# Draining the pipeline at the end: FC2's last chunk of the second-to-last batch deferred, and the final FFN pass reordered across PE, Vector and GpSimd

A Trainium2 kernel in raw Bass, reviewed for correctness before it was run.

## The reference

~~~python
import numpy as np
import jax
import jax.numpy as jnp
def _softmax(x, axis=-1):
    return jax.nn.softmax(x, axis=axis)
def _gelu(x):
    return jax.nn.gelu(x, approximate=True)
def _silu(x):
    return jax.nn.silu(x)
def _sigmoid(x):
    return jax.nn.sigmoid(x)
def _layernorm(x, axis=-1, eps=1e-05):
    m = jnp.mean(x, axis=axis, keepdims=True)
    v = jnp.var(x, axis=axis, keepdims=True)
    return (x - m) / jnp.sqrt(v + eps)
def _scatter_add(tgt, idx, src, axis=0):
    return tgt.at[idx].add(src)
def _segment_sum(src, seg, n):
    return jax.ops.segment_sum(src, seg, n)
kernel_name = 'mk_seq_preln_d1_jaxref_r4_aad26a'
def setup_inputs(seed: int=0):
    np.random.seed(seed)
    _w = jnp.asarray
    def _L0_attn_setup():
        import jax, jax.numpy as jnp
        import numpy as np
        N_HEADS = 16
        CHUNK = 128
        def _phi(x):
            return jax.nn.elu(x) + 1.0
        key = jax.random.key(seed)
        ks = jax.random.split(key, 5)
        d = 256
        scale = (2.0 / (d + d)) ** 0.5
        W = lambda k: jax.random.normal(k, (d, d), jnp.float32) * scale
        return {'x': jax.random.normal(ks[0], (4, 1024, d), jnp.float32), 'Wq': W(ks[1]), 'bq': jnp.zeros((d,), jnp.float32), 'Wk': W(ks[2]), 'bk': jnp.zeros((d,), jnp.float32), 'Wv': W(ks[3]), 'bv': jnp.zeros((d,), jnp.float32), 'Wo': W(ks[4]), 'bo': jnp.zeros((d,), jnp.float32)}
    _L0_attn_in = _L0_attn_setup()
    def _L0_ffn_setup():
        import jax, jax.numpy as jnp
        import numpy as np
        B, S, H, F, G = (8, 512, 256, 1024, 128)
        EPS = 1e-05
        def _dequant(q, scales, g):
            K, N = q.shape
            w = (q.astype(jnp.float32) - 128.0).reshape(K // g, g, N) * scales[:, None, :]
            return w.reshape(K, N)
        key = jax.random.key(seed)
        ks = jax.random.split(key, 8)
        x = jax.random.normal(ks[0], (B, S, H), dtype=jnp.float32)
        ln_gamma = jnp.ones((H,), jnp.float32)
        ln_beta = jnp.zeros((H,), jnp.float32)
        fc1_q = jax.random.randint(ks[1], (H, F), 0, 64, dtype=jnp.int32)
        fc2_q = jax.random.randint(ks[2], (F, H), 0, 64, dtype=jnp.int32)
        fc1_scales = jax.random.uniform(ks[3], (H // G, F), jnp.float32) * 0.02 + 0.001
        fc2_scales = jax.random.uniform(ks[4], (F // G, H), jnp.float32) * 0.02 + 0.001
        fc1_bias = jax.random.normal(ks[5], (F,), jnp.float32) * 0.02
        fc2_bias = jax.random.normal(ks[6], (H,), jnp.float32) * 0.02
        return {'x': x, 'ln_gamma': ln_gamma, 'ln_beta': ln_beta, 'fc1_q': fc1_q, 'fc1_scales': fc1_scales, 'fc1_bias': fc1_bias, 'fc2_q': fc2_q, 'fc2_scales': fc2_scales, 'fc2_bias': fc2_bias}
    _L0_ffn_in = _L0_ffn_setup()
    _d = {'L0_attn_x': _L0_attn_in['x'], 'L0_attn_Wq': _L0_attn_in['Wq'], 'L0_attn_bq': _L0_attn_in['bq'], 'L0_attn_Wk': _L0_attn_in['Wk'], 'L0_attn_bk': _L0_attn_in['bk'], 'L0_attn_Wv': _L0_attn_in['Wv'], 'L0_attn_bv': _L0_attn_in['bv'], 'L0_attn_Wo': _L0_attn_in['Wo'], 'L0_attn_bo': _L0_attn_in['bo'], 'L0_ffn_ln_gamma': _L0_ffn_in['ln_gamma'], 'L0_ffn_ln_beta': _L0_ffn_in['ln_beta'], 'L0_ffn_fc1_q': _L0_ffn_in['fc1_q'], 'L0_ffn_fc1_scales': _L0_ffn_in['fc1_scales'], 'L0_ffn_fc1_bias': _L0_ffn_in['fc1_bias'], 'L0_ffn_fc2_q': _L0_ffn_in['fc2_q'], 'L0_ffn_fc2_scales': _L0_ffn_in['fc2_scales'], 'L0_ffn_fc2_bias': _L0_ffn_in['fc2_bias']}
    _x0 = _d['L0_attn_x']
    _d['L0_attn_x'] = jax.random.normal(jax.random.fold_in(jax.random.key(seed), 1), (32, 512, 256), dtype=_x0.dtype)
    del _x0
    return _d
def reference(L0_attn_x, L0_attn_Wq, L0_attn_bq, L0_attn_Wk, L0_attn_bk, L0_attn_Wv, L0_attn_bv, L0_attn_Wo, L0_attn_bo, L0_ffn_ln_gamma, L0_ffn_ln_beta, L0_ffn_fc1_q, L0_ffn_fc1_scales, L0_ffn_fc1_bias, L0_ffn_fc2_q, L0_ffn_fc2_scales, L0_ffn_fc2_bias):
    def _L0_attn_ref(x, Wq, bq, Wk, bk, Wv, bv, Wo, bo):
        import jax, jax.numpy as jnp
        import numpy as np
        N_HEADS = 16
        CHUNK = 128
        def _phi(x):
            return jax.nn.elu(x) + 1.0
        b, s, dm = x.shape
        h = N_HEADS
        d = dm // h
        def proj(W, bias):
            y = x @ W.T + bias
            return y.reshape(b, s, h, d).transpose(0, 2, 1, 3).reshape(b * h, s, d)
        q = _phi(proj(Wq, bq))
        k = _phi(proj(Wk, bk))
        v = proj(Wv, bv)
        C = CHUNK
        n = s // C
        to_chunks = lambda t: t.reshape(b * h, n, C, d).transpose(1, 0, 2, 3)
        qc, kc, vc = (to_chunks(q), to_chunks(k), to_chunks(v))
        mask = jnp.tril(jnp.ones((C, C), bool))
        def step(carry, inp):
            S, z = carry
            qi, ki, vi = inp
            scores = jnp.einsum('bqd,bkd->bqk', qi, ki)
            scores = jnp.where(mask, scores, jnp.zeros((), scores.dtype))
            num = jnp.einsum('bqk,bkd->bqd', scores, vi) + jnp.einsum('bqd,bde->bqe', qi, S)
            kcum = jnp.cumsum(ki, axis=1) + z[:, None, :]
            den = jnp.sum(qi * kcum, axis=-1, keepdims=True)
            out = num / den
            S2 = S + jnp.einsum('bkd,bke->bde', ki, vi)
            z2 = z + ki.sum(axis=1)
            return ((S2, z2), out)
        init = (jnp.zeros((b * h, d, d), x.dtype), jnp.zeros((b * h, d), x.dtype))
        _, outs = jax.lax.scan(step, init, (qc, kc, vc))
        out = outs.transpose(1, 0, 2, 3).reshape(b, h, s, d).transpose(0, 2, 1, 3).reshape(b, s, dm)
        return out @ Wo.T + bo
    def _L0_ffn_ref(x, ln_gamma, ln_beta, fc1_q, fc1_scales, fc1_bias, fc2_q, fc2_scales, fc2_bias):
        import jax, jax.numpy as jnp
        import numpy as np
        B, S, H, F, G = (8, 512, 256, 1024, 128)
        EPS = 1e-05
        def _dequant(q, scales, g):
            K, N = q.shape
            w = (q.astype(jnp.float32) - 128.0).reshape(K // g, g, N) * scales[:, None, :]
            return w.reshape(K, N)
        residual = x
        mu = jnp.mean(x, axis=-1, keepdims=True)
        var = jnp.mean(jnp.square(x - mu), axis=-1, keepdims=True)
        h = (x - mu) * jax.lax.rsqrt(var + EPS) * ln_gamma + ln_beta
        hf = h.reshape(-1, H)
        w1 = _dequant(fc1_q, fc1_scales, G)
        y = hf @ w1 + fc1_bias
        y = jax.nn.silu(y)
        w2 = _dequant(fc2_q, fc2_scales, G)
        z = y @ w2 + fc2_bias
        return residual + 0.5 * z.reshape(residual.shape)
    x = L0_attn_x
    x = x + _L0_attn_ref(_layernorm(x, axis=-1), L0_attn_Wq, L0_attn_bq, L0_attn_Wk, L0_attn_bk, L0_attn_Wv, L0_attn_bv, L0_attn_Wo, L0_attn_bo)
    x = x + _L0_ffn_ref(_layernorm(x, axis=-1), L0_ffn_ln_gamma, L0_ffn_ln_beta, L0_ffn_fc1_q, L0_ffn_fc1_scales, L0_ffn_fc1_bias, L0_ffn_fc2_q, L0_ffn_fc2_scales, L0_ffn_fc2_bias)
    return x
_drawn_inputs = setup_inputs
def setup_inputs(seed=0):
    import zlib
    import numpy as np
    out = dict(_drawn_inputs(seed))
    spreads = {'L0_attn_bq': (0.0, 0.8),
     'L0_attn_bk': (0.0, 0.8),
     'L0_attn_bv': (0.0, 0.1),
     'L0_attn_bo': (0.0, 0.1),
     'L0_ffn_ln_gamma': (1.0, 0.2),
     'L0_ffn_ln_beta': (0.0, 0.1)}
    factors = {'L0_attn_Wq': 7.211, 'L0_attn_Wk': 3.922, 'L0_ffn_fc1_bias': 8.0, 'L0_ffn_fc2_bias': 8.0}
    for name, (base, spread) in spreads.items():
        noise = np.random.default_rng([zlib.crc32(name.encode()), seed]).standard_normal(out[name].shape)
        drawn = base * np.exp(spread * noise) if base else spread * noise
        out[name] = jnp.asarray(drawn.astype(out[name].dtype))
    for name, factor in factors.items():
        out[name] = (out[name] * factor).astype(out[name].dtype)
    return out
~~~

## The kernel before

This version passed the check below.

Parts that the change does not touch are left out, as marked.

~~~python
from contextlib import ExitStack
import concourse.bass as bass
from concourse import mybir
import numpy as np
F32 = mybir.dt.float32
F32R = mybir.dt.float32r
I32 = mybir.dt.int32
ALU = mybir.AluOpType
ACT = mybir.ActivationFunctionType
P = 128
EPS = 1e-5
class Event:
    def __init__(self, sem, per, step=1, early=0):
        self.sem, self.per, self.step, self.early = sem, per, step, early
    def done(self, instruction):
        return instruction.then_inc(self.sem, self.step)
    def value(self, batch, k):
        return (batch + self.early) * (self.per * self.step) + (k + 1) * self.step
class Waiter:
    def __init__(self, engine, i):
        self.engine, self.i, self.known = engine, i, {}
    def alone(self, event, shift=0, k=None):
        self.need(event, shift, k)
        self.engine.sem_inc(self.idle, 1)
    def need(self, event, shift=0, k=None):
        k = event.per - 1 if k is None else k
        if self.known.get((id(event), shift), -1) >= k:
# ... lines 28 to 32 left out
def build(nc, x, wq_t, bq, wk_t, bk, wv_t, bv, wo_t, bo, gamma, beta, q1, sc1, b1, q2, sc2, b2, out):
    B, S, D = x.shape
    F = q1.shape[1]
    HEADS = 16
    HD = D // HEADS
    C = S // P
    T = D // P
    HT = HEADS // T
    FT = F // P
    HALF = P // 2
    U = C * T
    PAIRS = HT // 2
    ROWS = 6 * HD
    HV = HT // 2
    G1, G2 = sc1.shape[0], sc2.shape[0]
    SLOTS = 4
# ... lines 49 to 51 left out
    with ExitStack() as ctx:
        def sb(name, shape, dtype=F32):
            return ctx.enter_context(nc.sbuf_tensor(name, shape, dtype))
        def bank(name):
            return ctx.enter_context(nc.psum_tensor(name, [P, 512], F32))
        def sem(name):
            return ctx.enter_context(nc.semaphore(name))
# ... lines 59 to 98 left out
        q_hi, q_lo = (tile_[:, :, :].rearrange("p h q -> p (h q)").rearrange("p (t s) -> p t s", t=T) for tile_ in probs)
        s_hi, s_lo = sb("s_hi", [P, FT, S], F32R), sb("s_lo", [P, FT, S], F32R)
        stats1, stats2 = sb("stats1", [P, C, 6]), sb("stats2", [P, C, 6])
        mv1, mv2 = sb("mv1", [P, C, 2]), sb("mv2", [P, C, 2])
# ... lines 103 to 108 left out
        def by_group(ap):
            return ap.rearrange("p (g n) -> p g n", n=D)
        w1_i = [flat(tile_[:, :, :]).bitcast(I32) for tile_ in (res, xb)]
        w2_i = [by_group(flat(silu_f[:, 2 * n:2 * n + 2, :])).bitcast(I32) for n in range(2)]
        sc2_b = [res, x1]
        w2_f = [res, x_hat]
        k_rows, q_rows = (nc.dram_tensor(f"{n}_rows", [T, 2, P, S], F32, kind="Internal").ap() for n in "kq")
        num = [bank(f"num{t}") for t in range(T)]
        state_acc = bank("state_acc")
        sc = [bank(f"sc{r}") for r in range(2)]
        ring = [bank(f"ring{n}") for n in range(3)]
        RING = {"ht0": 0, "v1": 2, "kt1": 1, "f1a": 0, "f1b": 2, "f2a": 1, "f2b": 0, "f3a": 2, "f3b": 1, "rb0": 0,
                "f4a": 2, "f4b": 0, "f5a": 1, "f5b": 2, "rb1": 0, "f6a": 1, "f6b": 0, "f7a": 2, "f7b": 1,
                "xt0": 0, "xt1": 2, "k0": 0, "q0": 1, "z0": 0, "wo0": 2, "z1": 1}
        USES = list(RING)
        NEXT_USES = {"xt0", "xt1", "k0", "q0"}
        BORROWED = {"v0": state_acc, "kt0": state_acc, "ht1": num[0], "f0a": num[0], "f0b": num[1], "wo1": num[0]}
        FFN_USES = {"ht0", "ht1", "z0", "z1"} | {f"f{j}{ab}" for j in range(FT) for ab in "ab"}
        SCORES = {(0, 0): 0, (0, 1): 1, (1, 0): 0, (1, 1): 1, (2, 0): 0, (2, 1): 1, (3, 0): 0, (3, 1): 2,
                  (4, 0): 1, (4, 1): 0, (5, 0): 2, (5, 1): 1, (6, 0): 0, (6, 1): 2, (7, 0): 1, (7, 1): 0}
        STEPS = list(SCORES)
        def score_bank(u, r):
            return (*sc, state_acc)[SCORES[u, r]]
        def score_before(u, r):
            earlier = [s for s in STEPS[:STEPS.index((u, r))] if SCORES[s] == SCORES[u, r]]
            return earlier[-1] if earlier else None
        def qk_bank(is_q, m):
            return sc[is_q] if m else ring_bank("kq"[is_q] + "0")
        state = k_tok[:, :, :].rearrange("p c (a x) -> p (c a) x", a=2)
        def state_sums(t):
            return state_acc[:, t * (C - 1) * 32:(t + 1) * (C - 1) * 32]
        def den_tok(t):
            return num[1][:, 2 * P:4 * P].rearrange("p (x g h) -> p g x h", x=2, h=32)[:, 2 * t:2 * t + 2, :, 0:HT]
        TAIL = ((num[0], num[1]), (state_acc, ring[0]), (ring[1], ring[2]))
        def ffn_bank(j, t, A):
            return ring_bank(f"f{j}{'ab'[t]}") if A else TAIL[j % 3][t]
        def z_bank(n, A):
            return ring_bank(f"z{n}") if A else sc[n]
        def ring_bank(use):
            return BORROWED[use] if use in BORROWED else ring[RING[use]]
        def ev(name, per, **more):
            return Event(sem(name), per, **more)
        load = ev("load", 1, step=16)
        ln1_st = ev("ln1_st", 1)
        ln1_mv = ev("ln1_mv", 1)
        ln1_ve = ev("ln1_ve", 1)
        ln1_r = ev("ln1_r", 1)
        xhat = ev("xhat", 1)
        e_xb = ev("e_xb", 1)
        xt_pe, xt_h, xt_l = ev("xt_pe", T), ev("xt_h", T), ev("xt_l", T)
        qk_pe, qk_exp, qk_clip, phi = ev("qk_pe", 2 * T), ev("qk_exp", 2 * T), ev("qk_clip", 2 * T), ev("phi", 2 * T)
        v_pe, v_sb = ev("v_pe", C // 2), ev("v_sb", C)
# ... lines 161 to 171 left out
        den_pe, den_sb, den_tr, rden, rspread, rb_pe, rb_sb = ev("den_pe", 1), ev("den_sb", 1), ev("den_tr", 1), ev("rden", 1), ev("rspread", 1), ev("rb_pe", T), ev("rb_sb", T)
        attn, at_h, at_l = ev("attn", T), ev("at_h", T), ev("at_l", T)
        wo_pe, e_x1 = ev("wo_pe", C // 2), ev("e_x1", C // 2)
        ln2_st, ln2_mv, ln2_ve, ln2_r = ev("ln2_st", 1), ev("ln2_mv", 1), ev("ln2_ve", 1), ev("ln2_r", 1)
# ... lines 176 to 178 left out
        F_ = dict(early=1)
        res_m, e_res = ev("res_m", 1, **F_), ev("e_res", 1, **F_)
        ht_pe, ht_h, ht_l = ev("ht_pe", T, **F_), ev("ht_h", T, **F_), ev("ht_l", T, **F_)
        f_pe = ev("f_pe", T * FT, **F_)
        f_a, f_b = ev("f_a", FT, **F_), ev("f_b", FT, **F_)
        silu, sh, sl = ev("silu", FT, **F_), ev("sh", FT, **F_), ev("sl", FT, **F_)
        z_pe, e_out = ev("z_pe", C // 2, **F_), ev("e_out", C // 2, **F_)
        store = ev("store", 2, step=16, **F_)
# ... lines 187 to 191 left out
        LAST_READ = {
# ... lines 193 to 198 left out
        def free_bank(w, use, present):
# ... lines 200 to 222 left out
            while m > n - 1 - len(USES):
# ... lines 224 to 232 left out
                m -= 1
        def pe_split3(e, target, pairs, ready=None):
            n = 0
            for t, ((lh, ll), (rh, rl)) in enumerate(pairs):
                if ready:
                    ready(t)
                for a, b in ((lh, rh), (lh, rl), (ll, rh)):
                    last = e.matmul(target, a, b, start=(n == 0), stop=(n == 3 * len(pairs) - 1))
                    n += 1
            return last
        def pe_projection(e, w, n, m, s, present):
            if m:
                w.need(masked["kq".index(n)], s - 1)
            else:
                free_bank(w, n + "0", present)
            cols = slice(m * P, (m + 1) * P)
# ... lines 249 to 251 left out
        def pe_tokens(e, w, n, lhs, use, present, event):
            free_bank(w, use, present)
            for h in range(2):
                toks = slice((2 * int(use[-1]) + h) * P, (2 * int(use[-1]) + h + 1) * P)
                last = pe_split3(e, ring_bank(use)[:, h * D:(h + 1) * D], [
                    ((lhs[0][:, t, toks], lhs[1][:, t, toks]), (w_hi[n][:, t, :], w_lo[n][:, t, :])) for t in range(T)])
            event.done(last)
        def pe_transposes(e, w, src, t, use, present, event, chunk_ready=None):
            free_bank(w, use, present)
            for c in range(C):
                if chunk_ready:
                    chunk_ready(c)
                last = e.transpose(ring_bank(use)[:, c * P:(c + 1) * P], src[:, c, t * P:(t + 1) * P], ident[:, :])
            event.done(last)
        def pe_iteration(e, i, A, Fn, N, N2, preparation=None, bias_products=None, first=False):
            w = Waiter(e, i)
            present = {u for u in USES if (Fn if u in FFN_USES else N if u in NEXT_USES else A)}
            def x_transposes():
                w.need(xhat, 1)
                for t in range(T):
                    pe_transposes(e, w, x_hat, t, f"xt{t}", present, xt_pe)
            def ffn_in():
                for t in range(T):
                    pe_transposes(e, w, hn2, t, f"ht{t}", present, ht_pe, lambda c: w.need(e_hn2, -1, c))
            def fc1(j):
                if not Fn:
                    return
                w.need(ht_l, -1)
                cols = slice(j * P, (j + 1) * P)
                for t in range(T):
                    if A or j == 0:
                        free_bank(w, f"f{j}{'ab'[t]}", present)
                    elif j == 1:
                        w.need(masked[1], -1)
                    elif j == 2:
                        w.need(e_out, -2)
                    else:
                        w.need(f_b, -1, j - 3)
                    bank_ = ffn_bank(j, t, A)
                    e.matmul(bank_[:, :], w1_q[:, t, cols], gt_hi[:, t, :], start=True, stop=False)
                    f_pe.done(e.matmul(bank_[:, :], w1_q[:, t, cols], gt_lo[:, t, :], start=False, stop=True))
            def fc2(c):
                if not Fn:
                    return
                w.need(sh, -1)
                w.need(sl, -1)
                n, h = divmod(c, 2)
                if h == 0:
                    free_bank(w, f"z{n}", present)
                toks = slice(c * P, (c + 1) * P)
                last = pe_split3(e, ring_bank(f"z{n}")[:, h * D:(h + 1) * D], [
                    ((s_hi[:, j, toks], s_lo[:, j, toks]), (w2_hi[:, j, :], w2_lo[:, j, :])) for j in range(FT)])
                if h:
                    z_pe.done(last)
            def fc2_group(j):
                w.need(sh, -1, j)
                w.need(sl, -1, j)
                if j == 0:
                    for r in range(2):
                        w.need(masked[r], -1)
                for c in range(C):
                    n, h = divmod(c, 2)
                    toks = slice(c * P, (c + 1) * P)
                    z = z_bank(n, A)[:, h * D:(h + 1) * D]
                    e.matmul(z, s_hi[:, j, toks], w2_hi[:, j, :], start=(j == 0 and h == 0), stop=False,
                             skip_group_check=True)
                    e.matmul(z, s_hi[:, j, toks], w2_lo[:, j, :], start=False, stop=False, skip_group_check=True)
                    last = e.matmul(z, s_lo[:, j, toks], w2_hi[:, j, :], start=False, stop=(j == FT - 1),
                                    skip_group_check=True)
                    if j == FT - 1 and h:
                        z_pe.done(last)
            def k_transposes(n):
                w.need(phi, 0, 2)
                free_bank(w, f"kt{n}", present)
                for h in range(2):
                    for t in range(T):
                        c = 2 * n + h
                        last = e.transpose(ring_bank(f"kt{n}")[:, (h * T + t) * P:(h * T + t + 1) * P],
                                           phi_k[:, t, c * P:(c + 1) * P], ident[:, :])
                kt_pe.done(last)
            def scores(u):
                t, c = divmod(u, C)
                if c == 0:
                    w.need(k_in[t], 0)
                    w.need(q_in[t], 0)
                toks = slice(c * P, (c + 1) * P)
                for r in range(2):
                    if u == 0:
                        w.need(phi, 0, 2 + r)
                    before = score_before(u, r)
                    if before:
                        w.need(masked[before[1]], 0, before[0])
                    elif score_bank(u, r) is state_acc:
                        w.need(snap, 0)
                    for n in range(2):
                        pair = 2 * r + n
                        last = e.matmul(score_bank(u, r)[:, 2 * n * P:2 * (n + 1) * P], k_stack[:, t, pair, toks],
                                        q_stack[:, t, pair, :, toks], start=True, stop=True)
                sc_pe.done(last)
            def from_state(u):
                t, c = divmod(u, C)
                if c:
                    w.need(snap, 0, t)
                    last = e.matmul(num[t][:, c * P:(c + 1) * P], state[:, t * (C - 1) + c - 1, :],
                                    phi_q[:, t, c * P:(c + 1) * P], start=False, stop=False, skip_group_check=True)
                    if c == C - 1:
                        num_pe.done(last)
# ... lines 359 to 372 left out
            def values(u):
# ... lines 374 to 388 left out
                av_pe.done(last)
            def denominators(shift):
                w.need(qkcum, shift)
                if A and shift:
                    w.need(attn, 0)
                for t in range(T):
                    for half in range(2):
                        g = 2 * t + half
                        last = e.matmul(num[1][32 * g:32 * g + 32, 0:2 * P], head_one[:, :],
                                        qk[:, t, 2 * P * half:2 * P * (half + 1)], start=True, stop=True,
                                        skip_group_check=True)
                den_pe.done(last)
            def denominators_back(shift):
                w.need(den_sb, shift)
                for x in range(2):
                    last = e.transpose(num[1][:, (2 + x) * P:(3 + x) * P], den_rows[:, x * P:(x + 1) * P], ident[:, :])
                den_tr.done(last)
            def spread_reciprocals(t):
# ... lines 407 to 414 left out
                    pe_projection(e, w, "k", m, 1, present)
                    pe_projection(e, w, "q", m, 1, present)
            def project_v(n):
                if A:
                    w.need(xt_l)
                    pe_tokens(e, w, "v", (xt_hi, xt_lo), f"v{n}", present, v_pe)
            project_v(0)
            if first:
                denominators(0)
            if Fn:
                ffn_in()
            project_v(1)
            if first:
                denominators_back(0)
            if A:
                scores(0)
                k_transposes(0)
                k_transposes(1)
            fc1(0)
            fc1(1)
            if not A and Fn:
                fc1(2)
                for j in range(FT):
                    if j + 3 < FT:
                        fc1(j + 3)
                    fc2_group(j)
                return
            fc1(2)
            if A:
                scores(1)
                update_states()
                values(0)
            for u in range(2, U, 2):
                if u < U - 2:
                    fc1(2 * (u // 2) + 1)
                if u == U - 2:
                    fc1(FT - 1)
                if A and u < U - 2:
                    spread_reciprocals(u // 2 - 1)
                if A:
                    scores(u)
                if u < U - 2:
                    fc1(2 * (u // 2) + 2)
                elif N:
                    x_transposes()
                if A:
# ... lines 461 to 468 left out
            if A:
                values(U - 1)
                from_state(U - 1)
            project_kq(1)
            if bias_products:
                bias_products()
            fc2(0)
            if N:
                fc2(1)
            if A:
                w.need(at_l)
                for n in range(2):
                    pe_tokens(e, w, "o", (gt_hi, gt_lo), f"wo{n}", present, wo_pe)
            if not N:
                fc2(1)
            fc2(2)
            if A and N:
                denominators(1)
            fc2(3)
            if A and N:
                denominators_back(1)
        def half_probs(u, r):
            return probs[u % 2][:, r * HV:(r + 1) * HV, :]
        def mask_half(e, w, u, r):
            w.need(sc_pe, 0, u)
            if u >= 2:
                w.need(av_pe, 0, u - 2)
            else:
                w.need(av_pe, -1)
            masked[r].done(e.tensor_tensor(
                half_probs(u, r), score_bank(u, r)[:, :].rearrange("p (h q) -> p h q", h=HV),
                causal[:, None, :].to_broadcast([P, HV, P]), ALU.mult))
        def ve_norm_x(e, w, s):
            w.need(load, s)
            w.need(xhat, s - 1)
            for c in range(C):
                last = e.bn_stats(stats1[:, c, :], x_in[:, c, :])
# ... lines 506 to 510 left out
            w.need(ln1_mv, s)
            ln1_ve.done(e.tensor_scalar(ve1[:, :], mv1[:, :, 1], EPS, None, ALU.add))
        def ve_x_hat(e, w, s, c):
            w.need(ln1_r, s)
# ... lines 515 to 517 left out
            if c == C - 1:
                xhat.done(last)
        def ve_lo(e, w, bank_, hi, lo, t, hi_event, shift, event):
            w.need(hi_event, shift, t)
            event.done(e.tensor_tensor(lo[:, t, :], bank_, hi[:, t, :].bitcast(F32), ALU.subtract))
        def ve_iteration(e, i, A, Fn, N, N2, preparation=(None, None, None)):
            w = Waiter(e, i)
            def features(n, s):
                m, is_q = n // 2, n % 2
                w.need(qk_exp, s, n)
                w.need(num_pe, s - 1, m)
                dst = phi_q if is_q else phi_k
                phi.done(e.scalar_tensor_tensor(
                    out=dst[:, m, :], in0=qk_bank(is_q, m)[:, :], scalar=bias_qk1[:, 1 - is_q, m:m + 1],
# ... lines 532 to 547 left out
            def ffn_scaled(j):
                w.need(f_pe, -1, T * j)
                if j >= SLOTS:
                    w.need(sl, -1, j - SLOTS)
                else:
                    w.need(sl, -2)
                f_a.done(e.tensor_scalar(silu_f[:, j % SLOTS, :], ffn_bank(j, 0, A)[:, :], scale_1[:, 0, j:j + 1],
                                         bias_1[:, j:j + 1], ALU.mult, ALU.add))
            def ffn_sum(j):
                if not Fn:
                    return
                if not A and 0 < j < FT - 1:
                    ffn_scaled(j + 1)
                w.need(f_a, -1, j)
                w.need(f_pe, -1, T * j + 1)
                slot = silu_f[:, j % SLOTS, :]
                f_b.done(e.scalar_tensor_tensor(out=slot, in0=ffn_bank(j, 1, A)[:, :], scalar=scale_1[:, 1, j:j + 1],
                                                in1=slot, op0=ALU.mult, op1=ALU.add))
                if not A and j == 0:
                    ffn_scaled(1)
            def mask(u):
# ... lines 569 to 572 left out
                    mask_half(e, w, u, r)
            def snapshots(t):
                w.need(upd_pe, 0)
                ns = slice(t * (C - 1), (t + 1) * (C - 1))
                snap.done(e.tensor_tensor(
                    state[:, ns, :].rearrange("p n (g x) -> p n g x", x=32),
                    state_sums(t).rearrange("p (n x) -> p n x", x=32)[:, :, None, :].to_broadcast([P, C - 1, HT // 2, 32]),
                    head_ones[:, :].rearrange("p (g x) -> p g x", x=32)[:, None, :, :].to_broadcast([P, C - 1, HT // 2, 32]),
                    ALU.mult))
            def reciprocals():
                w.need(den_tr, 0)
                for t in range(T):
                    last = e.reciprocal(rden_tok[:, t, :, :].rearrange("p (a x) h -> p a x h", a=2), den_tok(t))
                rden.done(last)
            def attention(t):
                w.need(rb_sb, 0, t)
                w.need(num_pe, 0, t)
                attn.done(e.tensor_tensor(qk[:, t, :], num[t][:, :], qk[:, t, :], ALU.mult))
            def final(n):
                w.need(z_pe, -1, n)
                w.need(e_res, -1)
                w.need(store, -2)
                cs = slice(2 * n, 2 * n + 2)
                e_out.done(e.scalar_tensor_tensor(
                    out=clip[:, n, :], in0=z_bank(n, A)[:, :], scalar=0.5,
                    in1=res[:, cs, :].rearrange("p c d -> p (c d)"), op0=ALU.mult, op1=ALU.add))
            if A:
                reciprocals()
            def residual():
                w.need(res_c, -1)
                w.need(e_out, -2)
                for c in range(C):
                    last = e.tensor_scalar(res[:, c, :], x1[:, c, :], res_mul[:, c:c + 1], res_add[:, c:c + 1],
                                           ALU.mult, ALU.add)
                res_m.done(last)
            if Fn and A:
                residual()
            if Fn:
                for t in range(T):
                    w.need(ht_h, -1, t)
                    ht_l.done(e.scalar_tensor_tensor(
                        out=gt_lo[:, t, :], in0=ring_bank(f"ht{t}")[:, :], scalar=gamma_c[:, t:t + 1],
                        in1=gt_hi[:, t, :].bitcast(F32), op0=ALU.mult, op1=ALU.subtract))
            if Fn and not A:
                residual()
            if N:
                for c in range(C):
                    ve_x_hat(e, w, 1, c)
            if preparation[0]:
                preparation[0]()
            def input_lo():
                if N:
                    for t in range(T):
                        ve_lo(e, w, ring_bank(f"xt{t}")[:, :], xt_hi, xt_lo, t, xt_h, 1, xt_l)
            if A:
                mask(0)
            if Fn and not A:
                ffn_scaled(0)
            ffn_sum(0)
            ffn_sum(1)
            if A:
                mask(1)
            ffn_sum(2)
            if A:
                snapshots(0)
                snapshots(1)
                mask(2)
            ffn_sum(3)
            ffn_sum(4)
            if A:
                mask(3)
                mask(4)
            ffn_sum(5)
            ffn_sum(6)
            if A:
                mask(5)
                mask(6)
                attention(0)
            ffn_sum(7)
            input_lo()
            if A:
                mask(7)
# ... lines 655 to 666 left out
            if N:
# ... lines 668 to 672 left out
                split_lo(1, 1)
            if Fn and N:
                final(0)
            if N:
                cumulate(1, 1)
            if A:
                w.need(e_xb)
                w.need(res_m, -1)
                for n in range(2):
                    w.need(wo_pe, 0, n)
                    cs = slice(2 * n, 2 * n + 2)
                    e_x1.done(e.tensor_tensor(x1[:, cs, :], ring_bank(f"wo{n}")[:, :].rearrange("p (c d) -> p c d", c=2),
                                              xb[:, cs, :], ALU.add))
                w.need(e_x1)
                for c in range(C):
# ... lines 688 to 691 left out
                    last = e.bn_aggr(mv2[:, c, :], stats2[:, c, :])
                ln2_mv.done(last)
                w.need(ln2_mv, 0)
                e.tensor_scalar(ln2_in[:, 0, :], mv2[:, :, 1], EPS, None, ALU.add)
                ln2_ve.done(e.tensor_scalar(ln2_in[:, 1, :], mv2[:, :, 1], 1.0 + EPS, EPS * EPS, ALU.mult, ALU.add))
            if N2:
                ve_norm_x(e, w, 2)
            if preparation[1]:
                preparation[1]()
            if A:
                w.need(ln2_r, 0)
                ln2_b.done(e.scalar_tensor_tensor(out=hn2_add[:, :], in0=mv2[:, :, 0], scalar=-1.0, in1=ln2_rstd[:, 1, :],
                                                  op0=ALU.mult, op1=ALU.mult))
                e.tensor_scalar(res_mul[:, :], ln2_rstd[:, 0, :], 1.0, None, ALU.add)
                res_c.done(e.scalar_tensor_tensor(out=res_add[:, :], in0=mv2[:, :, 0], scalar=-1.0, in1=ln2_rstd[:, 0, :],
                                                  op0=ALU.mult, op1=ALU.mult))
            if Fn and not N:
                final(0)
            if Fn:
                final(1)
        def ac_iteration(e, i, A, Fn, N, N2, preparation=None):
            w = Waiter(e, i)
            def transposed_hi(use, t, pe_event, hi, shift, event):
                w.need(pe_event, shift, t)
                event.done(e.activation(hi[:, t, :], ring_bank(use)[:, :], ACT.Copy))
            def ffn_scaled(j):
                if not (Fn and A):
                    return
                w.need(f_pe, -1, T * j)
                if j >= SLOTS:
                    w.need(sl, -1, j - SLOTS)
                else:
                    w.need(k_out[j % T], 0)
                f_a.done(e.activation(silu_f[:, j % SLOTS, :], ring_bank(f"f{j}a")[:, :], ACT.Identity,
                                      bias=bias_1[:, j:j + 1], scale=scale_1[:, 0, j:j + 1]))
            def ffn_silu(j):
                if not Fn:
                    return
                slot = silu_f[:, j % SLOTS, :]
                w.need(f_b, -1, j)
                silu.done(e.activation(slot, slot, ACT.Silu))
                w.need(silu, -1, j)
                w.need(z_pe, -2)
                sh.done(e.activation(s_hi[:, j, :], slot, ACT.Copy))
            def k_split_hi(t, s):
                w.need(sl, s - 2)
                w.need(phi, s, 2 * t)
                e_kh.done(e.activation(k_hi[:, t, :].bitcast(F32R), phi_k[:, t, :], ACT.Copy))
# ... lines 740 to 743 left out
            def exponentials(t, s):
                for n in (2 * t, 2 * t + 1):
                    m, is_q = n // 2, n % 2
                    w.need(qk_pe, s, n)
                    if n >= 2:
                        w.need(phi, s, n - 2)
                    else:
                        w.need(phi, s - 1)
                        w.need(store, s - 3)
# ... lines 753 to 811 left out
            def attention_hi(t):
                if A:
                    w.need(attn, 0, t)
                    w.need(f_pe, -1)
                    at_h.done(e.activation(gt_hi[:, t, :], qk[:, t, :], ACT.Copy))
# ... lines 817 to 825 left out
            if N:
# ... lines 827 to 832 left out
                w.need(den_pe, 1)
                den_sb.done(e.activation(den_rows[:, :], num[1][:, 0:2 * P], ACT.Copy))
        def po_norm(e, w, s):
            w.need(ln1_ve, s)
            w.need(xhat, s - 1)
            ln1_r.done(e.tensor_tensor(rstd1[:, :], ve1[:, :], minus_half[:, 0, :], ALU.pow))
        def po_iteration(e, i, A, Fn, N, N2):
            w = Waiter(e, i)
            def ffn_lo(j):
                if not Fn:
                    return
                w.need(sh, -1, j)
                w.need(z_pe, -2)
                sl.done(e.tensor_tensor(s_lo[:, j, :], silu_f[:, j % SLOTS, :], s_hi[:, j, :].bitcast(F32), ALU.subtract))
            ffn_lo(0)
            ffn_lo(1)
            for j in range(2, FT):
                if A and j == FT - 2:
                    w.need(x_again, 0)
                    e_xb.done(e.tensor_tensor(xb[:, :, :], xb[:, :, :], bias_o[:, None, :].to_broadcast([P, C, D]), ALU.add))
                ffn_lo(j)
            if Fn:
                w.need(res_m, -1)
                e_res.done(e.tensor_tensor(res[:, :, :], res[:, :, :], bias_2[:, None, :].to_broadcast([P, C, D]), ALU.add))
            if N:
                for t in range(T):
                    w.need(kcum, 1, t)
                    w.need(phi, 1, 2 * t + 1)
                    qkcum.done(e.tensor_tensor(qk[:, t, :], qk[:, t, :], phi_q[:, t, :], ALU.mult))
            if A:
                w.need(ln2_ve, 0)
                w.need(e_hn2, -1)
                w.need(res_c, -1)
                ln2_r.done(e.tensor_tensor(ln2_rstd[:, :, :], ln2_in[:, :, :], minus_half[:, :, :], ALU.pow))
            if N2:
                po_norm(e, w, 2)
        def sp_load(e, w, s, batch):
            w.need(xhat, s - 1)
            load.done(e.dma_start(x_in[:, :, :], x_v[batch]))
        def sp_load_again(e, w, s, batch):
            w.need(e_x1, s - 1)
            x_again.done(e.dma_start(xb[:, :, :], x_v[batch]))
        def sp_stack(e, w, t, s):
# ... lines 876 to 886 left out
            for n, part in enumerate((0, 0, 1)):
                for odd in range(2):
                    first = HD * (2 * n + odd)
                    e.dma_start(q_stack[first:first + HD, t, :, odd, :].bitcast(F32),
                                q_rows[t, part].rearrange("(g a r) n -> a r g n", g=PAIRS, a=2)[odd])\
                        .then_inc(q_in[t].sem, 16)
        def sp_iteration(e, i, A, Fn, N, N2, preparation=None):
            w = Waiter(e, i)
            def sp_store(n):
# ... lines 896 to 909 left out
            if Fn:
                sp_store(1)
        def run(e, iteration, ffn_preparation=None, **first):
            iteration(e, 0, True, False, True, True, **first)
            if ffn_preparation:
# ... lines 915 to 924 left out
        WORDER = "kqvo"
        V_W1, V_BIAS_O, V_BETA, V_W2, V_BIAS_2 = 3, 4, 5, 6, 7
        CONSTS = 6 + 6 + 1 + 1
# ... lines 928 to 934 left out
        def _(e):
# ... lines 936 to 944 left out
            e.wait_ge(p_zero, 1)
            sp_iteration(e, -1, False, False, True, True, lambda: e.wait_ge(p_v, V_W1))
            for n in range(2):
                e.dma_start(w2_i[n], q2[n * F // 2:(n + 1) * F // 2, :].rearrange("(g p) n -> p g n", p=P))\
# ... lines 949 to 952 left out
            with nc.allow_non_contiguous_dma("small vectors of the FFN, a feature per partition"):
                for dst, src in ((bias_1in[:, :], b1), *((scale_1[:, t, :], sc1[t]) for t in range(T))):
                    e.dma_start(dst, per_feature(src)).then_inc(p_late, 16)
            e.dma_start(bias_2[:, :], on_all(b2)).then_inc(p_late, 16)
            sp_iteration(e, 0, True, False, True, True)
            with e.Fori(1, B - 2) as i:
# ... lines 959 to 961 left out
            sp_iteration(e, B, False, True, False, False)
            e.wait_ge(store.sem, store.value(B - 1, 1))
        @block.scalar
        def _(e):
# ... lines 966 to 1015 left out
        def _(e):
# ... lines 1017 to 1021 left out
            def projections():
                weights_lo("kq")
                e.wait_ge(p_bias, 16 * 2)
                e.tensor_scalar(bias_qk1[:, :, :], bias_qk[:, :, :], 1.0, None, ALU.add).then_inc(p_v, 1)
                e.tensor_scalar(bias_qkm[:, :, :], bias_qk[:, :, :], -1.0, None, ALU.mult).then_inc(p_v, 1)
            e.memset(q_stack[:, 1, :, :, :].bitcast(F32), 0.0).then_inc(p_zero, 1)
            early(e, ht_l, f_b, e_out, res_m)
# ... lines 1029 to 1043 left out
            e.wait_ge(p_pe, 1)
            e.tensor_tensor(bias_o[:, :], num[0][:, 0:D], bias_o[:, :], ALU.add).then_inc(p_v, 1)
            e.tensor_scalar(beta_w1[:, :, :], num[0][:, D:D + T * FT].rearrange("p (t j) -> p t j", t=T), 1.0, None,
                            ALU.mult).then_inc(p_v, 1)
            def ffn_preparation():
                e.wait_ge(p_late, 16 * 4)
                e.tensor_scalar(bias_2[:, :], bias_2[:, :], 0.5, None, ALU.mult).then_inc(p_v, 1)
                e.wait_ge(p_v, V_BETA)
                e.tensor_tensor(beta_w1[:, :, :], beta_w1[:, :, :], scale_1[:, :, :], ALU.mult).then_inc(p_v, 1)
                e.wait_ge(p_v, V_BIAS_2 + 1)
                e.tensor_tensor(beta_w1[:, 0, :], beta_w1[:, 0, :], beta_w1[:, 1, :], ALU.add).then_inc(p_v, 1)
                e.wait_ge(p_v, V_BIAS_2 + 2)
                e.tensor_tensor(bias_1[:, :], beta_w1[:, 0, :], bias_1in[:, :], ALU.add).then_inc(p_v, 1)
            def weights_2_lo():
                for n in range(2):
# ... lines 1059 to 1065 left out
        def _(e):
            e.wait_ge(p_const, 7)
            early(e, ht_pe, f_pe, z_pe)
            def bias_products():
# ... lines 1070 to 1079 left out
                last.then_inc(p_pe, 1)
            pe_iteration(e, -1, False, False, True, True, lambda: e.wait_ge(p_split_v, 2), bias_products)
            e.wait_ge(p_split_v, len(WORDER))
            run(e, pe_iteration, first=True)
_INS = ["x", "wq_t", "bq", "wk_t", "bk", "wv_t", "bv", "wo_t", "bo", "gamma", "beta", "q1", "sc1", "b1", "q2", "sc2", "b2"]
def kernel(L0_attn_x, L0_attn_Wq, L0_attn_bq, L0_attn_Wk, L0_attn_bk, L0_attn_Wv, L0_attn_bv, L0_attn_Wo, L0_attn_bo,
# ... lines 1086 to 1096 left out
    for name in _INS:
        a = np.ascontiguousarray(values[name])
        arrays[f"in_{name}"] = a
        args.append(nc.dram_tensor(f"in_{name}", a.shape, mybir.dt.from_np(a.dtype), kind="ExternalInput").ap())
    out = nc.dram_tensor("out", arrays["in_x"].shape, F32, kind="ExternalOutput").ap()
# ... lines 1102 to 1105 left out
~~~

## The change

The change shortens the tail of a software pipeline in which attention of one batch overlaps the FFN of the previous one. The iteration without a next batch leaves FC2 chunk 3 to the attention-free pass, where PE runs it while the last FFN's first inputs are being prepared, and Vector finishes that batch's second half from the same bank. FC1 now waits for each half of its transposed input separately, and FC2 waits for each slice of the activations when no next batch follows. In the last pass the low-part products come after the high-part ones, and the residual moves behind the first FFN steps.

~~~diff
--- before.py
+++ after.py
@@ -138,9 +138,9 @@
         def state_sums(t):
             return state_acc[:, t * (C - 1) * 32:(t + 1) * (C - 1) * 32]
         def den_tok(t):
             return num[1][:, 2 * P:4 * P].rearrange("p (x g h) -> p g x h", x=2, h=32)[:, 2 * t:2 * t + 2, :, 0:HT]
-        TAIL = ((num[0], num[1]), (state_acc, ring[0]), (ring[1], ring[2]))
+        TAIL = ((num[1], num[0]), (state_acc, ring[0]), (ring[1], ring[2]))
         def ffn_bank(j, t, A):
             return ring_bank(f"f{j}{'ab'[t]}") if A else TAIL[j % 3][t]
         def z_bank(n, A):
             return ring_bank(f"z{n}") if A else sc[n]
@@ -275,12 +275,14 @@
                     pe_transposes(e, w, hn2, t, f"ht{t}", present, ht_pe, lambda c: w.need(e_hn2, -1, c))
             def fc1(j):
                 if not Fn:
                     return
-                w.need(ht_l, -1)
                 cols = slice(j * P, (j + 1) * P)
                 for t in range(T):
-                    if A or j == 0:
+                    w.need(ht_l, -1, t)
+                    if not A and j == 0:
+                        w.need(attn, -1, 1)
+                    elif A:
                         free_bank(w, f"f{j}{'ab'[t]}", present)
                     elif j == 1:
                         w.need(masked[1], -1)
                     elif j == 2:
@@ -289,37 +291,39 @@
                         w.need(f_b, -1, j - 3)
                     bank_ = ffn_bank(j, t, A)
                     e.matmul(bank_[:, :], w1_q[:, t, cols], gt_hi[:, t, :], start=True, stop=False)
                     f_pe.done(e.matmul(bank_[:, :], w1_q[:, t, cols], gt_lo[:, t, :], start=False, stop=True))
-            def fc2(c):
+            def fc2(c, shift=-1):
                 if not Fn:
                     return
-                w.need(sh, -1)
-                w.need(sl, -1)
                 n, h = divmod(c, 2)
                 if h == 0:
                     free_bank(w, f"z{n}", present)
+                def slices(j):
+                    w.need(sh, shift, j if not N else FT - 1)
+                    w.need(sl, shift, j if not N else FT - 1)
                 toks = slice(c * P, (c + 1) * P)
                 last = pe_split3(e, ring_bank(f"z{n}")[:, h * D:(h + 1) * D], [
-                    ((s_hi[:, j, toks], s_lo[:, j, toks]), (w2_hi[:, j, :], w2_lo[:, j, :])) for j in range(FT)])
+                    ((s_hi[:, j, toks], s_lo[:, j, toks]), (w2_hi[:, j, :], w2_lo[:, j, :])) for j in range(FT)], slices)
                 if h:
                     z_pe.done(last)
             def fc2_group(j):
                 w.need(sh, -1, j)
-                w.need(sl, -1, j)
                 if j == 0:
                     for r in range(2):
                         w.need(masked[r], -1)
+                def target(c):
+                    return z_bank(c // 2, A)[:, c % 2 * D:(c % 2 + 1) * D]
                 for c in range(C):
-                    n, h = divmod(c, 2)
                     toks = slice(c * P, (c + 1) * P)
-                    z = z_bank(n, A)[:, h * D:(h + 1) * D]
-                    e.matmul(z, s_hi[:, j, toks], w2_hi[:, j, :], start=(j == 0 and h == 0), stop=False,
+                    e.matmul(target(c), s_hi[:, j, toks], w2_hi[:, j, :], start=(j == 0 and c % 2 == 0), stop=False,
                              skip_group_check=True)
-                    e.matmul(z, s_hi[:, j, toks], w2_lo[:, j, :], start=False, stop=False, skip_group_check=True)
-                    last = e.matmul(z, s_lo[:, j, toks], w2_hi[:, j, :], start=False, stop=(j == FT - 1),
-                                    skip_group_check=True)
-                    if j == FT - 1 and h:
+                    e.matmul(target(c), s_hi[:, j, toks], w2_lo[:, j, :], start=False, stop=False, skip_group_check=True)
+                w.need(sl, -1, j)
+                for c in range(C):
+                    last = e.matmul(target(c), s_lo[:, j, c * P:(c + 1) * P], w2_hi[:, j, :], start=False,
+                                    stop=(j == FT - 1), skip_group_check=True)
+                    if j == FT - 1 and c % 2:
                         z_pe.done(last)
             def k_transposes(n):
                 w.need(phi, 0, 2)
                 free_bank(w, f"kt{n}", present)
@@ -429,8 +433,10 @@
             if A:
                 scores(0)
                 k_transposes(0)
                 k_transposes(1)
+            if not A:
+                fc2(3, -2)
             fc1(0)
             fc1(1)
             if not A and Fn:
                 fc1(2)
@@ -483,9 +489,10 @@
                 fc2(1)
             fc2(2)
             if A and N:
                 denominators(1)
-            fc2(3)
+            if N:
+                fc2(3)
             if A and N:
                 denominators_back(1)
         def half_probs(u, r):
             return probs[u % 2][:, r * HV:(r + 1) * HV, :]
@@ -587,15 +594,15 @@
             def attention(t):
                 w.need(rb_sb, 0, t)
                 w.need(num_pe, 0, t)
                 attn.done(e.tensor_tensor(qk[:, t, :], num[t][:, :], qk[:, t, :], ALU.mult))
-            def final(n):
-                w.need(z_pe, -1, n)
-                w.need(e_res, -1)
-                w.need(store, -2)
+            def final(n, shift=-1, bank_=None):
+                w.need(z_pe, shift, n)
+                w.need(e_res, shift)
+                w.need(store, shift - 1)
                 cs = slice(2 * n, 2 * n + 2)
                 e_out.done(e.scalar_tensor_tensor(
-                    out=clip[:, n, :], in0=z_bank(n, A)[:, :], scalar=0.5,
+                    out=clip[:, n, :], in0=(bank_ or z_bank(n, A))[:, :], scalar=0.5,
                     in1=res[:, cs, :].rearrange("p c d -> p (c d)"), op0=ALU.mult, op1=ALU.add))
             if A:
                 reciprocals()
             def residual():
@@ -612,10 +619,10 @@
                     w.need(ht_h, -1, t)
                     ht_l.done(e.scalar_tensor_tensor(
                         out=gt_lo[:, t, :], in0=ring_bank(f"ht{t}")[:, :], scalar=gamma_c[:, t:t + 1],
                         in1=gt_hi[:, t, :].bitcast(F32), op0=ALU.mult, op1=ALU.subtract))
-            if Fn and not A:
-                residual()
+            if not A:
+                final(1, -2, z_bank(1, True))
             if N:
                 for c in range(C):
                     ve_x_hat(e, w, 1, c)
             if preparation[0]:
@@ -632,8 +639,10 @@
             ffn_sum(1)
             if A:
                 mask(1)
             ffn_sum(2)
+            if not A and Fn:
+                residual()
             if A:
                 snapshots(0)
                 snapshots(1)
                 mask(2)
@@ -706,9 +715,9 @@
                 res_c.done(e.scalar_tensor_tensor(out=res_add[:, :], in0=mv2[:, :, 0], scalar=-1.0, in1=ln2_rstd[:, 0, :],
                                                   op0=ALU.mult, op1=ALU.mult))
             if Fn and not N:
                 final(0)
-            if Fn:
+            if Fn and (N or not A):
                 final(1)
         def ac_iteration(e, i, A, Fn, N, N2, preparation=None):
             w = Waiter(e, i)
             def transposed_hi(use, t, pe_event, hi, shift, event):
@@ -850,9 +859,15 @@
                 if A and j == FT - 2:
                     w.need(x_again, 0)
                     e_xb.done(e.tensor_tensor(xb[:, :, :], xb[:, :, :], bias_o[:, None, :].to_broadcast([P, C, D]), ALU.add))
                 ffn_lo(j)
-            if Fn:
+                if not A and j in (4, 5):
+                    w.need(res_m, -1)
+                    for c in (2 * j - 8, 2 * j - 7):
+                        last = e.tensor_tensor(res[:, c, :], res[:, c, :], bias_2[:, :], ALU.add)
+                    if j == 5:
+                        e_res.done(last)
+            if Fn and A:
                 w.need(res_m, -1)
                 e_res.done(e.tensor_tensor(res[:, :, :], res[:, :, :], bias_2[:, None, :].to_broadcast([P, C, D]), ALU.add))
             if N:
                 for t in range(T):
~~~

## The check

The check is the build for the chip, then a run in the instruction-level simulator with its race detector on. The run must end, and the outputs must be finite and agree with the reference within bounds. The ways it can end:

A. it passes
B. a data race: two accesses to the same memory (SBUF, PSUM or DRAM) that nothing orders, a PSUM bank conflict among them
C. a semaphore race: a wait that different increments can meet, or an increment or clear that is not ordered with a wait and can change what the wait sees
D. deadlock or hang: instructions wait on each other for ever, whether the build finds the cycle, the simulator stops, or the run times out
E. NaN or inf turns up in an output or on the way
F. wrong values: finite, but they differ from the reference by more than the check allows
G. a read of memory that was never written or still holds another tile's data, or an access out of bounds
H. the build refuses the kernel: no space, an operand or instruction that the hardware rules do not allow, or a check of the builder such as low-precision accumulation
I. the chip stops the program with an error

## The review, before the run

The passes run with i = -1 (A and Fn false), 0 (Fn false), the steady ones, B-1 (N false), and B (A false, Fn true). Each new condition has to hold for both passes without A.

**Least trusted: `if not A: final(1, -2, z_bank(1, True))` in `ve_iteration`.**
- The replaced line was guarded by `Fn and not A`; this one is not, and `final` has no `Fn` test. PE's counterpart `fc2(3, -2)` is safe because `fc2` returns on `not Fn`.
- PE and SP visibly run i = -1 with A and Fn false. Vector's call lies in omitted lines, but its `preparation` hooks and `ve_x_hat(e, w, 1, c)` imply the same pass.
- None of the waits at i = -1 holds. `z_pe` asks (-3+1)·2+2 = -2, `e_res` asks -1, `store` asks -64. Values at or below zero already occur there in the passing version, for example `num_pe` with `s - 1`, so the build should accept them.
- The instruction therefore runs right after the first normalisation statistics. It reads `ring[1]`, whose first PE write (`q0`) depends on an `xhat` that Vector signals only later. That PSUM was never written, so it holds NaN.
- It also reads `res`. `w1_i` makes `res` the landing buffer for `q1`, and no wait on that DMA precedes `final`. The Trainium skill's "DMA: Bandwidth & Descriptors" says only the full completion count shows that data has landed. A DMA write to `res` and a Vector read of it are unordered.
- It adds one `e_out` increment. If `early` credits batch -1 with 2, batch 0's first half is `value(0, 0)` = 3, which the stray increment already meets. Any store waiting on it could read `clip` before `final(0)` writes it.

**Second doubt: `w.need(ht_l, -1, t)` in steady passes.** `f0a` and `ht1` both borrow `num[0]`. Previously `fc1(0)` waited for both halves before touching it. Now t = 0 waits only for half 0 and relies on `free_bank`, whose body is hidden. If that omits `ht1`'s last reader, PE overwrites the bank under Vector's read.

**Pass B, checked.**
- `TAIL[0]` swap: t = 0 writes `num[1]` after `attn(-1, 1)`; t = 1 writes `num[0]` after `ht_l(-1, 1)`, the last read of `ht1`. Safe.
- Deferred chunk: `fc2(2)` leaves its half in `ring[1]`, and `fc2(3, -2)` fills the other half. The Trainium skill's "PSUM — Partial Sum Buffer" says a starting matmul clears bits, not data, so chunk 2 survives.
- Counts at the end: `z_pe` and `e_out` each get one increment for that batch in pass B-1 and one in pass B. They balance.
- `fc1(2)` waits `e_out(-2)` before reusing `ring[1]`; Vector's deferred `final` precedes it and needs only PE's earlier chunk. No cycle.
- Activations: `sh` and `sl` wait for `z_pe(-2)`, so `s_hi` and `s_lo` are not replaced before chunk 3 has read them.
- `residual()` after `ffn_sum(2)`: `fc1(3)` is issued before `fc2_group(0)`, and GpSimd waits `res_m` only at j = 4. No cycle.
- GpSimd's split bias covers chunks 0 to 3, with one `e_res` increment.
- `fc2_group`: the start on the even chunk comes before the odd chunk's writes in each bank, and the low-part products only accumulate.
- SP can wait in pass B-1's last store until Vector's pass B; the deferred `final` needs only batch B-3's stores.

Shapes, dtypes and arithmetic are otherwise unchanged.

The stray prologue instruction fails in any case. What is reported first depends on whether `q1`'s DMA was issued before it. That load belongs to the opening transfers, and Vector first waits for x, so the unordered access to `res` is likely seen first; otherwise the NaN or unwritten read shows.

A 0.05, B 0.44, C 0.02, D 0.03, E 0.22, F 0.03, G 0.18, H 0.02, I 0.01.

Forecast: B.

## The result

The version read memory that it had not written, or went out of bounds.

~~~text
RuntimeError: Attempt to read data for psum tensor ring1 (id: 7) accessed memory that's uninitialized
~~~

## The repair

A later version passed the same check. Against the failing version:

~~~diff
--- before.py
+++ after.py
@@ -614,19 +614,19 @@
                 res_m.done(last)
             if Fn and A:
                 residual()
             if Fn:
                 for t in range(T):
                     w.need(ht_h, -1, t)
                     ht_l.done(e.scalar_tensor_tensor(
                         out=gt_lo[:, t, :], in0=ring_bank(f"ht{t}")[:, :], scalar=gamma_c[:, t:t + 1],
                         in1=gt_hi[:, t, :].bitcast(F32), op0=ALU.mult, op1=ALU.subtract))
-            if not A:
+            if Fn and not A:
                 final(1, -2, z_bank(1, True))
             if N:
                 for c in range(C):
                     ve_x_hat(e, w, 1, c)
             if preparation[0]:
                 preparation[0]()
             def input_lo():
                 if N:
                     for t in range(T):
@@ -854,19 +854,19 @@
                 w.need(z_pe, -2)
                 sl.done(e.tensor_tensor(s_lo[:, j, :], silu_f[:, j % SLOTS, :], s_hi[:, j, :].bitcast(F32), ALU.subtract))
             ffn_lo(0)
             ffn_lo(1)
             for j in range(2, FT):
                 if A and j == FT - 2:
                     w.need(x_again, 0)
                     e_xb.done(e.tensor_tensor(xb[:, :, :], xb[:, :, :], bias_o[:, None, :].to_broadcast([P, C, D]), ALU.add))
                 ffn_lo(j)
-                if not A and j in (4, 5):
+                if Fn and not A and j in (4, 5):
                     w.need(res_m, -1)
                     for c in (2 * j - 8, 2 * j - 7):
                         last = e.tensor_tensor(res[:, c, :], res[:, c, :], bias_2[:, :], ALU.add)
                     if j == 5:
                         e_res.done(last)
             if Fn and A:
                 w.need(res_m, -1)
                 e_res.done(e.tensor_tensor(res[:, :, :], res[:, :, :], bias_2[:, None, :].to_broadcast([P, C, D]), ALU.add))
             if N:
~~~

## Which parts matter

Each of these was run through the same check:

- only the part of the repair at lines 623 to 623 (from `if not A:`) of the failing version: failed with a data race ("RaceCondition: Single-core race (core 0) / READ(res) without proper synchronization with prior op WRITE(res) that updates p_wdma_1 to 16, but this READ only waited on p_wdma_1 >= 0. The prior op is SDMA packets on HWDGE queue of SP (qSPDynamicHW) engines 0,1,2,3,4,5,6,7,8,9,10,11,12,13,14,15 (#6 on engine 0). / Prior Instruction I-58 :  SP DMACopy out=[dt.int32@res_set:[[1024, 128], [1, 1024]]] in=[dt.int32@in_q1_set:[[1024, 128], [1, 1024]]] queue=qSPDynamicHW mode=Copy oob_is_err=True cce_op=AluOpType.bypass single_packet=False ant_dge_precooked=True  ")
- only the part of the repair at lines 863 to 863 (from `if not A and j in (4, 5):`) of the failing version: read memory that it had not written, or went out of bounds, as before

## Why

**The fault.** Two new blocks issue their instructions under `not A` with no test of `Fn`. Two passes have A false: pass B, which has an FFN, and the prologue pass i = -1, which has none (`pe_iteration(e, -1, False, False, True, True, ...)`). Both blocks belong only to pass B.

**The reported failure comes from Vector.** The old `if Fn and not A: residual()` became `if not A: final(1, -2, z_bank(1, True))`. `final` has no `Fn` test of its own. `z_bank(1, True)` is `ring_bank("z1")`, which is `ring[1]` because `RING` has `"z1": 1`.

If `need` waits for `value(i + shift, k)`, nothing holds the call at i = -1:
- `z_pe`: (-3+1)·2 + 2 = -2.
- `e_res`: (-3+1)·1 + 1 = -1.
- `store`: (-4+1)·32 + 32 = -64.

In that pass `ring[1]` first appears as the bank of `q0`. That projection depends on `xhat`, which Vector's own `ve_x_hat` signals later in program order. So `final` reads a bank that nothing has written, and the tool says `psum tensor ring1 (id: 7) accessed memory that's uninitialized`.

**A second fault lay behind it, in GpSimd.** The old `if Fn:` around the bias addition became `if Fn and A:`, plus `if not A and j in (4, 5):` inside the loop. At i = -1 `ffn_lo` returns at once, but this block still runs. Its wait on `res_m` asks (-2+1)·1 + 1 = 0, so it orders nothing. It reads and writes `res`, which `w1_i` makes the landing buffer of `q1`.

**What the repair does.** The runs of parts decide.
- With only line 623 repaired, the ring1 message goes and a race appears: `READ(res)` against the SP copy of `in_q1_set`, having `only waited on p_wdma_1 >= 0`.
- With only line 863 repaired, the ring1 failure stays.
- With both repaired, the check passes.

Line 623 therefore removes the reported failure, and line 863 is needed as well. The printed race message does not show the reading instruction. That it is the GpSimd addition follows from line 863 being the only other line of the repair.

Both guards are cures. Pass -1 has no FFN result to finish and no residual to bias, so the work should not be issued there. They also remove one stray `e_out` and one stray `e_res` increment. By `value`, batch 0's `e_res` asks for (0+1)·1 + 1 = 2. If the start credits one, the stray increment would already meet that and let `final` run before the bias was added (not run).

The rest of the change stands unaltered in the version that passed: the `TAIL` swap, the per-half `ht_l` wait, the slice waits in `fc2`, the reordered `fc2_group` and the later `residual()`. PE's `fc2(3, -2)` is also under `not A`, but `fc2` returns on `not Fn`.

**Not settled.** Vector's `final` reads `res` too. Whether that read also races with the `q1` load is unknown, because both runs that keep it stop at ring1. It is also not shown whether the load was issued before that read.

## On a chip

It would probably do harm, though nothing was run on a chip. By the skill's PSUM page nothing resets the banks within a process, so Vector would read leftover data (zeros in a fresh process), and no error is to be expected. By the code, the stray `e_out` and `e_res` increments could release later waits too soon, and GpSimd's addition could rewrite `q1` data in `res` before it becomes weights.

## The review in hindsight

The review named the cause: the missing `Fn` on Vector's `final`, the trivial waits at i = -1, and `ring[1]` unwritten before `q0`. It then chose B over G. The step that went wrong is "the unordered access to `res` is likely seen first".

That assumed an issue time for the `q1` load, whose line is left out, and an order in which the checks report. The unwritten bank is a fault whatever that issue time: `ve_x_hat` follows `final` in Vector's own program, so `ring[1]` is empty at that read however the DMA is timed. The surer of the two faults of one instruction deserved the larger chance. The review also split it between NaN (0.22) and an unwritten read (0.18), although an unwritten source is itself case G.

It missed the second fault. It opened with "Each new condition has to hold for both passes without A", yet filed "GpSimd's split bias covers chunks 0 to 3, with one `e_res` increment" under "Pass B, checked". The line `if not A and j in (4, 5):` lacks `Fn` just as Vector's does, and at i = -1 its `res_m` wait comes to 0. The `res` race that the review foresaw did appear in a run, but with Vector's read already guarded.

## What to carry to other kernels

When work moves into a pipeline's first or last pass, list every pass for which the new condition is true and evaluate each wait there with numbers. A target at or below zero orders nothing. Compare each new guard with the one it replaces, on every engine: here two engines lost the same `Fn`, and repairing Vector's alone uncovered GpSimd's.
